# A change to a kernel

A Trainium2 kernel in raw Bass. Each change is traced through the code before it is run; then its result is given, and at the end why.

## The inputs

From the reference program:

~~~python
kernel_name = 'mk_seq_postln_d2_jaxref_r8_c44c4c'
~~~

The reference program's inputs, by name, type and shape:

~~~text
L0_attn_x: float32 [4, 512, 128]
L0_attn_Wq: float32 [128, 512]
L0_attn_Wkv: float32 [128, 1024]
L0_attn_Wout: float32 [512, 128]
L0_attn_lambda_q1: float32 [32]
L0_attn_lambda_k1: float32 [32]
L0_attn_lambda_q2: float32 [32]
L0_attn_lambda_k2: float32 [32]
L0_attn_gamma: float32 [64]
L0_ffn_input_patterns: float32 [1024, 128]
L0_ffn_process_input_weights: float32 [512, 1024]
L0_ffn_process_values: float32 [512, 64]
L0_ffn_output_input_weights: float32 [1024, 64]
L0_ffn_output_patterns: float32 [1024, 128]
L1_attn_W_in: float32 [128, 384]
L1_attn_b_in: float32 [384]
L1_attn_W_out: float32 [128, 128]
L1_attn_b_out: float32 [128]
L1_attn_gamma: float32 [128]
L1_attn_beta: float32 [128]
L1_ffn_router_w: float32 [8, 128]
L1_ffn_w_fc: float32 [8, 512, 128]
L1_ffn_w_proj: float32 [8, 128, 512]
L1_ffn_shared_fc: float32 [512, 128]
L1_ffn_shared_proj: float32 [128, 512]
~~~

## The kernel

This version passes the check below. Parts that the changes do not touch are left out, as marked.

~~~python
from contextlib import ExitStack
import math
import numpy as np
import concourse.bass as bass
from concourse import mybir
F32 = mybir.dt.float32
F16 = mybir.dt.float16
ALU = mybir.AluOpType
ACT = mybir.ActivationFunctionType
AX = mybir.AxisListType
P = 128
D = 128
B = 4
S = 512
# ... lines 15 to 25 left out
N_IN, N_PROC, N_OUT, D_PV = 1024, 512, 1024, 64
# ... lines 27 to 33 left out
    def __init__(self, eng, sem, base=0):
        self.eng, self.sem, self.base, self.n = eng, sem, base, 0
# ... lines 36 to 39 left out
class Plan0:
    LEAD, TURN = 2, 4
    def __init__(self):
        self.G, self.N = 4 * B, 32 * B
        self.first = [("qk", 0), ("qk", 1), ("v", 0, 0), ("v", 0, 1)]
        self.order, self.extra = list(self.first), {}
# ... lines 46 to 74 left out
def attention0(nc, M):
    A, PS = Plan0(), M.PS
# ... lines 77 to 81 left out
    def sem(name):
        return ctx.enter_context(nc.semaphore(f"l0_{name}"))
    with ctx:
# ... lines 85 to 106 left out
        ms = sem("ms")
# ... lines 108 to 113 left out
        def part(g, low, k):
            return M.qk[:, g % 2, low, k, :]
# ... lines 116 to 119 left out
        def _(sp):
# ... lines 121 to 141 left out
        def _(pe):
            def slot(use):
                last = A.last_user(use)
                if last is not None:
                    if last[0] == "sc":
                        pe.wait_ge(exp_done, last[1] + 1)
                    elif last[0] == "qk":
                        pe.wait_ge(lo_done, last[1] + 1)
                    else:
                        pe.wait_ge(v_out, 2 * last[1] + last[2] + 1)
                return A.bank(use)
            def project(use):
                bank = slot(use)
                if use[0] == "qk":
                    g = use[1]
                    b, hp = g // 4, g % 4
                    pe.wait_ge(x_in[b], 16)
                    if g == 0:
                        pe.wait_ge(w_first, 16)
                    elif g == 1:
                        pe.wait_ge(w_in, 16 * (M.n_l0 + 1))
                    for k in range(2):
                        mm = pe.matmul(PS[:, bank + k, :], M.Wqk[:, hp, k, :], M.xT[:, b * S:(b + 1) * S], start=True, stop=True)
                else:
                    b, half = use[1:]
                    pe.wait_ge(x_in[b], 16)
                    for i in range(2):
                        t = b * S + (2 * half + i) * P
                        mm = pe.matmul(PS[:, bank + i, :], M.xT[:, t:t + P], M.Wv[:], start=True, stop=True)
                mm.then_inc(projected, 1)
# ... lines 172 to 187 left out
            def product(g, kt):
# ... lines 189 to 195 left out
                for j in range(2):
                    mm = pe.matmul(PS[64 * j:64 * j + 64, 7, :], M.V0[b % 2][:, kt, P * hp + DV0 * j:P * hp + DV0 * (j + 1)],
                                   M.turned[:, g % 2, j, kt, :], start=(kt == 0), stop=(kt == 3), skip_group_check=True)
                mm.then_inc(pv_done, 1)
            for use in A.first:
                project(use)
            for n in range(-A.LEAD, END + 8):
# ... lines 203 to 209 left out
                if n == N + A.TURN + 1:
# ... lines 211 to 216 left out
                    for i, b in enumerate((0, 1, 2)):
# ... lines 218 to 221 left out
                        for h in range(H0 // 2):
                            mm = pe.matmul(PS[32 * h:32 * h + 32, 4, :], M.blk[:, 32 * b:32 * b + 32], M.sqb[b][:, h, :],
                                           start=(b == 0), stop=(b == 2), skip_group_check=True)
                    mm.then_inc(ms, 1)
                if n in A.extra:
                    project(A.extra[n])
        @block.scalar
        def _(act):
            def high(use):
                g, bank = use[1], A.bank(use)
                act.wait_ge(projected, A.count[use])
                if g >= 2:
                    act.wait_ge(stack_in[(g - 2) % 4], 96 * ((g - 2) // 4 + 1))
                nc.scalar.activation(M.qk[:, g % 2, 0], PS[:, bank:bank + 2, :], ACT.Copy, scale=scale).then_inc(hi_done, 1)
# ... lines 236 to 254 left out
            for use in A.first:
                if use[0] == "qk":
                    high(use)
            act.wait_ge(own, 2)
            nc.scalar.activation(M.lams[:, 2:4], M.lams[:, 0:2], ACT.Exp).then_inc(lam_e, 1)
            for n in range(END + 9):
# ... lines 261 to 263 left out
                if use is not None and use[0] == "qk":
                    high(use)
# ... lines 266 to 268 left out
                if n == N + 1:
                    act.wait_ge(scored, N)
                    act.wait_ge(o_out, 8)
                    nc.scalar.activation(M.sqb[1], M.o[:, :, S:2 * S], ACT.Square).then_inc(sq_act, 1)
                if n == N + A.TURN:
# ... lines 274 to 276 left out
                    act.wait_ge(ms, 1)
# ... lines 278 to 284 left out
        def _(dve):
            def low(use):
                g, bank = use[1], A.bank(use)
                dve.wait_ge(hi_done, g + 1)
                if g >= 2:
                    dve.wait_ge(stack_in[(g - 2) % 4], 96 * ((g - 2) // 4 + 1))
                nc.vector.scalar_tensor_tensor(out=M.qk[:, g % 2, 1], in0=PS[:, bank:bank + 2, :], scalar=scale,
                                               in1=M.qk[:, g % 2, 0], op0=ALU.mult, op1=ALU.subtract).then_inc(lo_done, 1)
# ... lines 293 to 313 left out
            def join(n):
                dve.wait_ge(factor, n // 2 + 1)
                a, c = (M.Pr[:, (2 * n + i) % PRING, :] for i in range(2))
                nc.vector.scalar_tensor_tensor(out=a, in0=c, scalar=M.cc[:, n % 8:n % 8 + 1], in1=a,
                                               op0=ALU.mult, op1=ALU.add).then_inc(joined, 1)
            link = Links(dve, own)
            low(("qk", 0))
# ... lines 321 to 323 left out
            link(nc.vector.tensor_reduce(M.lams[:, 0:2], M.lamp[:], AX.X, ALU.add))
            low(("qk", 1))
# ... lines 326 to 331 left out
            link(nc.vector.tensor_scalar(M.nlam[:], M.lams[:, 4:5], -LAMBDA_INIT, None, ALU.add))
            for n in range(N + 1):
# ... lines 334 to 340 left out
                if use is not None:
                    if use[0] == "qk":
                        low(use)
# ... lines 344 to 351 left out
            for b in (0, 2):
                dve.wait_ge(o_out, 4 * b + 4)
                o = M.o[:, :, b * S:(b + 1) * S]
                nc.vector.tensor_tensor(M.sqb[b], o, o, ALU.mult).then_inc(prep, 1)
            dve.wait_ge(M.pre, 16 * M.n_pre)
            nc.vector.tensor_scalar(M.pat16[:, 0, :], M.patT, WSCALE, None, ALU.mult).then_inc(prep, 1)
            for h in range(H0 // 2):
                nc.vector.tensor_scalar(M.Wout[:, h, :], M.Wout[:, h, :], M.gam0[:, 0:1], 1.0 - LAMBDA_INIT, ALU.mult, ALU.mult)
            dve.wait_ge(prep, 4)
            nc.vector.scalar_tensor_tensor(out=M.pat16[:, 1, :], in0=M.patT, scalar=WSCALE, in1=M.pat16[:, 0, :],
                                           op0=ALU.mult, op1=ALU.subtract).then_inc(prep, 1)
            dve.wait_ge(roots, 2)
            nc.vector.tensor_tensor(M.inv[0], M.inv[0], M.s1T, ALU.add).then_inc(prep, 1)
# ... lines 365 to 395 left out
def attention1(nc, M):
    A, PS = Plan1(), M.PS
# ... lines 398 to 400 left out
    def sem(name):
        return ctx.enter_context(nc.semaphore(f"l1_{name}"))
    with ctx:
# ... lines 404 to 428 left out
        def _(sp):
# ... lines 430 to 454 left out
        def _(pool):
            def turn(nb, i, out, own, split):
# ... lines 457 to 462 left out
                nc.gpsimd.tensor_tensor(a, a, r, ALU.add).then_inc(own, 1)
# ... lines 464 to 473 left out
            def take_v(nb):
# ... lines 475 to 479 left out
                nc.gpsimd.tensor_tensor(
# ... lines 481 to 483 left out
                    ALU.add).then_inc(v_in, 1)
# ... lines 485 to 499 left out
            nc.gpsimd.tensor_tensor(M.x[:], M.x[:], M.x[:], ALU.add).then_inc(doubled, 1)
            pool.wait_ge(doubled, 2)
            nc.gpsimd.tensor_tensor(M.x[:], M.x[:], M.bo[:].rearrange("p (o d) -> p o d", o=1).broadcast_to([P, NT, D]),
                                    ALU.add)
            take_v(3)
        @block.tensor
        def _(pe):
# ... lines 507 to 524 left out
            def project(n):
                nb, i = A.early[n]
                bank, taken = A.early_bank(n)
                if taken:
                    pe.wait_ge(proj_out, taken)
                xb = M.xT[:, nb * S:(nb + 1) * S]
                if i < 4:
                    w_ = (M.WinR if i % 2 else M.Win)[:, (i // 2) * D:(i // 2 + 1) * D]
                    mm = pe.matmul(PS[:, bank, :], w_, xb, start=True, stop=True)
                else:
                    for c in range(4):
                        mm = pe.matmul(PS[:, bank, c * D:(c + 1) * D], xb[:, c * P:(c + 1) * P], M.Win[:, 2 * D:3 * D],
                                       start=True, stop=True)
                mm.then_inc(projected, 1)
# ... lines 539 to 546 left out
            def product(k):
# ... lines 548 to 555 left out
                for j in range(J):
                    h = w * J + j
                    mm = pe.matmul(PS[32 * j:32 * j + 32, 7, :], M.V1[b % 2][:, kt, 32 * h:32 * h + 32],
                                   M.Pr[:, (J * k + j) % RING, :], start=(kt == 0), stop=(kt == 3), skip_group_check=True)
                mm.then_inc(pv_done, 1)
            def warm(n, bank):
                for _ in range(n):
                    pe.matmul(PS[:, bank, :], M.wh[:, 0, 0:P], M.wl[:, 0, :], start=True, stop=True)
            for n in range(3):
                project(n)
# ... lines 566 to 568 left out
            for n in range(10):
# ... lines 570 to 573 left out
                project(n + 3)
            for j in range(J):
# ... lines 576 to 579 left out
                if j < 3:
                    project(13 + j)
# ... lines 582 to 604 left out
        def _(act):
            def exp(k, j):
                n = J * k + j
                act.wait_ge(st_ready, n + 1)
                if j == 0 and k >= 4:
                    act.wait_ge(pv_done, k - 3)
                nc.scalar.activation(M.Pr[:, n % RING, :], PS[:, 4 + n % 3, :], ACT.Exp, scale=A.scale).then_inc(exp_done, 1)
            def take_output(g):
                act.wait_ge(pv_done, 4 * (g + 1))
                b, w = g // W, g % W
                if b and w == 0:
                    act.wait_ge(k_split, B - 1)
                    if b >= 2:
                        act.wait_ge(v_in, b + 1)
                nc.scalar.activation(M.o[:, w, b * S:(b + 1) * S], PS[:, 7, :], ACT.Copy).then_inc(o_evac, 1)
            def take_projection(n):
                nb, i = A.early[n]
                act.wait_ge(projected, n + 1)
                if (nb, i) == (1, 4):
                    act.wait_ge(v_in, 1)
                src = PS[:, A.early_bank(n)[0], :]
                if i < 4:
                    col = (0, 2, 1, 3)[i]
                    nc.scalar.activation(raw(nb, i), src, ACT.Identity, bias=M.bqk[:, col:col + 1]).then_inc(proj_out, 1)
                else:
                    nc.scalar.activation(raw(nb, i), src, ACT.Copy).then_inc(proj_out, 1)
            for n in range(13):
                take_projection(n)
            for j in range(J):
                exp(0, j)
                if j < 3:
                    take_projection(13 + j)
            for k in range(K):
                for j in range(J):
                    if k + 1 < K:
                        exp(k + 1, j)
                    if k % 4 == 0 and k and j == 0:
                        take_output(k // 4 - 1)
            take_output(G - 1)
        @block.vector
        def _(dve):
            def reduce(use):
                g, qt, pair = use[1:]
                bank = A.bank(use)
                dve.wait_ge(ready, A.place[use] + 1)
                cols = M.negm[:, g % 2, 8 * pair:8 * pair + 8].rearrange("p (j q) -> p j q", q=4)[:, :, qt]
                nc.vector.tensor_reduce(cols, PS[:, bank:bank + 2, :], AX.X, ALU.max, negate=True).then_inc(freed, 1)
            def take_row(use):
                g = use[1]
                dve.wait_ge(ready, A.place[use] + 1)
                if g >= 2:
                    dve.wait_ge(max_in[g % 2], 16 * (g // 2))
                nc.vector.tensor_copy(M.mrow[g % 2][0:4 * J, :], PS[0:4 * J, A.bank(use), 0:P]).then_inc(freed, 1)
            for use in A.order[:A.step[0]]:
                if use[0] == "sm":
                    reduce(use)
                else:
                    take_row(use)
            for k in range(K):
                for use in A.slots(k):
                    if use[0] == "sm":
                        reduce(use)
                    elif use[0] == "turn":
                        take_row(use)
def spread(ap, n):
    p, a = ap.shape
    return ap.rearrange("p (a o) -> p a o", o=1).broadcast_to([p, a, n])
def l0_output(nc, M):
    PS = M.PS
    HP = H0 // 2
    NTI = N_IN // P
    I32 = mybir.dt.int32
    ctx = ExitStack()
    def sem(name):
        return ctx.enter_context(nc.semaphore(f"out0_{name}"))
    with ctx:
        own = sem("own")
        sq = sem("sq")
        ms = sem("ms")
        rms = sem("rms")
        inv = sem("inv")
# ... lines 686 to 691 stand in the diff
        yT = sem("yT")
        yT_c = sem("yT_c")
        y = sem("y")
        x1 = sem("x1")
        x1T = sem("x1T")
        x_hi = sem("x_hi")
        x_lo = sem("x_lo")
        acts = sem("acts")
        gelu = sem("gelu")
        block = ctx.enter_context(nc.Block())
        @block.sync
        def _(sp):
            M.load_ffn(sp)
        @block.vector
        def _(dve):
            link = Links(dve, own)
            def cut_rest(i):
                dve.wait_ge(cut_hi, i + 1)
                nc.vector.scalar_tensor_tensor(out=M.rest[i], in0=M.cut[i][:, 0, :], scalar=M.blk[:, 128:129], in1=M.inv[i],
                                               op0=ALU.mult, op1=ALU.add).then_inc(rest, 1)
            def stack_parts(i):
                dve.wait_ge(rest, i + 1)
                dve.wait_ge(cut_mid, i + 1)
                nc.vector.scalar_tensor_tensor(out=M.invs[i], in0=M.cut[i][:, 1, :], scalar=M.blk[:, 129:130], in1=M.rest[i],
                                               op0=ALU.mult, op1=ALU.add).then_inc(stacked, 1)
            def invert_last():
                dve.wait_ge(rms, 1)
# ... lines 719 to 739 stand in the diff
                for i in range(3):
                    link(nc.vector.scalar_tensor_tensor(out=u, in0=r, scalar=-0.5, in1=v, op0=ALU.mult, op1=ALU.mult))
                    link(nc.vector.tensor_tensor(u, u, r, ALU.mult))
                    link(nc.vector.scalar_tensor_tensor(out=r, in0=u, scalar=1.5, in1=r, op0=ALU.add, op1=ALU.mult))
                for t in range(TPB):
                    i = TPB * b + t
                    ins = nc.vector.tensor_scalar(M.x[:, i, :], M.x[:, i, :], M.mv[:, t, 0:1], M.rstd[:, t:t + 1],
                                                  ALU.subtract, ALU.mult)
                ins.then_inc(x1, 1)
            def low(b):
                dve.wait_ge(x_hi, b + 1)
                nc.vector.tensor_tensor(M.x16[:, 1, b * S:(b + 1) * S], PS[:, 7, :], M.x16[:, 0, b * S:(b + 1) * S],
                                        ALU.subtract).then_inc(x_lo, 1)
            cut_rest(0)
# ... lines 754 to 770 stand in the diff
                if i:
                    act.wait_ge(inv, 1)
                nc.scalar.activation(M.cut[i][:, 0, :], M.inv[i], ACT.Copy).then_inc(cut_hi, 1)
            def middle(i):
                act.wait_ge(rest, i + 1)
                nc.scalar.activation(M.cut[i][:, 1, :], M.rest[i], ACT.Copy).then_inc(cut_mid, 1)
            high(0)
            middle(0)
            nc.scalar.activation(M.sqb[B - 1], M.o[:, :, (B - 1) * S:B * S], ACT.Square).then_inc(sq, 1)
            act.wait_ge(ms, 1)
            nc.scalar.activation(M.inv[1], PS[:, 4, :], ACT.Sqrt).then_inc(rms, 1)
            def take_yT(b):
# ... lines 783 to 804 stand in the diff
                for h in range(first, last):
# ... lines 806 to 865 stand in the diff
    NTI, NTP, NTO = N_IN // P, N_PROC // P, N_OUT // P
    NC = 2 * NX
    LV, CD = 8, 15
    ctx = ExitStack()
    def sem(name):
        return ctx.enter_context(nc.semaphore(f"ffn_{name}"))
    with ctx:
        own = sem("own")
        zeroed = sem("zeroed")
        compared = sem("compared")
        counted = sem("counted")
        equal = sem("equal")
        greater = sem("greater")
        ranked = sem("ranked")
        rep = sem("rep")
        made = sem("made")
        taken = sem("taken")
        PART, LIN, REPT, AGG, LIN3, RES = range(1, 7)
        PART_C, REPT_C, AGG_C, RES_C = range(1, 5)
        lin_g = sem("lin_g")
        rx = sem("rx")
        turning = sem("turning")
        turned = sem("turned")
        high_done = sem("high_done")
        split = sem("split")
        pmax = sem("pmax")
        pexp = sem("pexp")
        prow = sem("prow")
        act3 = sem("act3")
        spreadb = sem("spread")
        var = sem("var")
        std = sem("std")
        std_z = sem("std_z")
        xn = sem("xn")
        xnT = sem("xnT")
        xnT_c = sem("xnT_c")
        w_in = [sem(f"w_in{i}") for i in range(M.NSTAGE)]
        w_hi = sem("w_hi")
        w_lo = sem("w_lo")
        l1_in = sem("l1_in")
        block = ctx.enter_context(nc.Block())
        @block.sync
        def _(sp):
            for c in range(NC):
                if c == M.NSTAGE:
                    M.load_l1(sp, l1_in)
                if c >= M.NSTAGE:
                    sp.wait_ge(w_lo, c - M.NSTAGE + 1)
                M.load_chunk(sp, c).then_inc(w_in[c % M.NSTAGE], 16)
            sp.wait_ge(l1_in, 16 * M.n_l1)
            for n, (dst, parts) in enumerate(M.sides):
                sp.wait_ge(split, n + 1)
                for r, i in enumerate(parts):
                    sp.dma_start(dst[0][r::4, 0, :], M.qk[0::4, 0, i, 0, :]).then_inc(M.set_in[0], 16)
        @block.gpsimd
        def _(pool):
            nc.gpsimd.memset(M.colb[:], 0.0).then_inc(zeroed, 1)
            nc.gpsimd.memset(M.eps2[:], EPS_LN * EPS_LN).then_inc(zeroed, 1)
            pool.wait_ge(made, LIN3)
            nc.gpsimd.memset(M.V[:], 0.0).then_inc(zeroed, 1)
            pool.wait_ge(zeroed, 3)
            nc.gpsimd.memset(M.V[:].rearrange("p k (h e) -> p k h e", e=32)[:, :, :, DH1], 1.0)
        @block.tensor
        def _(pe):
            def count(base):
                for l in range(LV):
                    pe.wait_ge(compared, base + l + 1)
                    for n in range(NTI):
                        mm = pe.matmul(PS[:, 4, 0:B * CD], M.ones16, M.cmp[:, n].rearrange("p b c -> p (b c)"),
                                       start=(n == 0), stop=(n == NTI - 1))
                    mm.then_inc(counted, 1)
            def rank(i):
                pe.wait_ge(equal, i)
                out = PS[:, 5, 0:NTI * B].rearrange("p (n b) -> p n b", b=B)
                pe.matmul(out, M.tri16, M.eq16[:], start=True, stop=False, skip_group_check=True)
                for n in range(NTI - 1):
                    pe.matmul(out[:, n + 1:NTI], M.ones16, M.eq16[:, n:n + 1].broadcast_to([P, NTI - 1 - n, B]),
                              start=False, stop=False, skip_group_check=True)
                pe.wait_ge(greater, i)
                pe.matmul(out, M.ones16, M.gts[:].rearrange("p (o b) -> p o b", o=1).broadcast_to([P, NTI, B]),
                          start=False, stop=True, skip_group_check=True).then_inc(ranked, 1)
# ... lines 947 to 949 left out
            for n in range(NTI):
                j = n % 4
                mm = pe.matmul(PS[32 * j:32 * j + 32, 0, :], M.colb[:, n, :], M.piwT[:, n, :], start=(n < 4), stop=(n >= 4),
                               skip_group_check=True)
# ... lines 954 to 972 left out
            for n in range(NTO):
                j = n % 4
                mm = pe.matmul(PS[32 * j:32 * j + 32, 3, 0:D], M.colb[:, n, :], M.opat[:, n, :], start=(n < 4), stop=(n >= 4),
                               skip_group_check=True)
# ... lines 977 to 981 left out
            def turn_x(b):
                pe.wait_ge(xn, b + 1)
                if b >= 2:
                    pe.wait_ge(xnT_c, b - 1)
                for t in range(TPB):
                    mm = pe.transpose(PS[:, 4 + b % 2, t * P:(t + 1) * P], M.xn[b][:, t, :], M.ident[:])
                mm.then_inc(xnT, 1)
            turn_x(0)
# ... lines 990 to 995 left out
            turn_x(1)
            turn_x(2)
            pe.wait_ge(var, B)
            pe.wait_ge(w_lo, NC)
            for _ in range(10):
                pe.matmul(PS[:, 2, :], M.wh[:, 0, 0:P], M.wl[:, 0, :], start=True, stop=True)
            turn_x(3)
        @block.scalar
        def _(act):
            def high(first, last):
                for c in range(first, last):
                    act.wait_ge(w_in[c % M.NSTAGE], 16 * (c // M.NSTAGE + 1))
                    nc.scalar.activation(M.wh[:, c, :], M.wst[:, c % M.NSTAGE, :], ACT.Copy, scale=WSCALE).then_inc(w_hi, 1)
            high(0, 8)
# ... lines 1010 to 1013 left out
            high(8, 10)
# ... lines 1015 to 1017 left out
            high(10, 14)
# ... lines 1019 to 1024 left out
            high(14, NC)
# ... lines 1026 to 1039 left out
            def norm(b):
                act.wait_ge(rx, b + 1)
                for t in range(TPB):
                    i = TPB * b + t
                    ins = nc.scalar.activation(M.xn[b][:, t, :], M.x[:, i, :], ACT.Identity, scale=M.rx[:, i:i + 1],
                                               bias=M.nbx[:, i:i + 1])
                ins.then_inc(xn, 1)
# ... lines 1047 to 1050 left out
            norm(0)
            root(1)
            take(0)
            norm(1)
            root(2)
            norm(2)
# ... lines 1057 to 1059 left out
            norm(3)
# ... lines 1061 to 1065 left out
        def _(dve):
            link = Links(dve, own)
            def low(c):
                if c < NC:
                    dve.wait_ge(w_hi, c + 1)
                    nc.vector.scalar_tensor_tensor(out=M.wl[:, c, :], in0=M.wst[:, c % M.NSTAGE, :], scalar=WSCALE,
                                                   in1=M.wh[:, c, :], op0=ALU.mult, op1=ALU.subtract).then_inc(w_lo, 1)
            def over(ap, n):
                return ap.rearrange("p (b o) -> p b o", o=1).broadcast_to([P, B, n])
            def select(x, k, i, scale, lows, wait):
                base = LV * (i - 1)
                xb = x.rearrange("p n (b o) -> p n b o", o=1).broadcast_to([P, NTI, B, CD])
                first = M.digits[:, 0, :].bitcast(F32)
                def compare(cand, l):
                    nc.vector.tensor_tensor(M.cmp[:], xb, cand, ALU.is_ge).then_inc(compared, 1)
                    if l >= wait:
                        low(lows + l - wait)
                    dve.wait_ge(counted, base + l + 1)
                def reached(weight, out):
                    link(nc.vector.tensor_scalar(M.hit[:], PS[:, 4, 0:B * CD], float(k), weight, ALU.is_ge, ALU.mult))
                    with nc.allow_low_precision(reason="a digit in place is a whole number of at most 15 times a power of two"):
                        link(nc.vector.tensor_reduce(out, M.hit[:].rearrange("p (b c) -> p b c", c=CD), AX.X, ALU.add))
                compare(first.rearrange("p (a b c) -> p a b c", a=1, b=1).broadcast_to([P, NTI, B, CD]), 0)
# ... lines 1089 to 1097 left out
                for l in range(1, LV):
                    cand = M.cand[:].bitcast(F32).rearrange("p (n b) c -> p n b c", n=1).broadcast_to([P, NTI, B, CD])
# ... lines 1100 to 1102 left out
                    if l >= wait:
                        low(lows + l - wait)
# ... lines 1105 to 1109 left out
                bound = M.word[:].bitcast(F32).rearrange("p (n b) -> p n b", n=1).broadcast_to([P, NTI, B])
                nc.vector.tensor_tensor(M.eq16[:], x, bound, ALU.is_equal).then_inc(equal, 1)
                link(nc.vector.tensor_tensor(M.gt16[:], x, bound, ALU.is_gt))
                with nc.allow_low_precision(reason="counts of at most 8"):
                    nc.vector.tensor_reduce(M.gts[:], M.gt16[:].rearrange("p n b -> p b n"), AX.X, ALU.add).then_inc(greater, 1)
                dve.wait_ge(ranked, i)
                dve.wait_ge(equal, i)
                link(nc.vector.scalar_tensor_tensor(out=M.pick[:], in0=PS[:, 5, 0:NTI * B].rearrange("p (n b) -> p n b", b=B),
                                                    scalar=float(k), in1=M.eq16[:], op0=ALU.is_lt, op1=ALU.mult))
                link(nc.vector.tensor_tensor(M.pick[:], M.pick[:], M.gt16[:], ALU.add))
# ... lines 1120 to 1124 left out
            for c in range(5, 9):
                low(c)
# ... lines 1127 to 1136 left out
            link(nc.vector.tensor_reduce(M.tops[:, 9:10], M.rowb[:], AX.X, ALU.add))
            link(nc.vector.reciprocal(M.tops[:, 10:11], M.tops[:, 9:10]))
            nc.vector.tensor_scalar(M.rowb[:], M.rowb[:], M.tops[:, 10:11], None, ALU.mult).then_inc(prow, 1)
            for c in range(9, 13):
                low(c)
            dve.wait_ge(act3, 1)
            select(M.act3[:], K_OUT, 2, 1.0, 13, 0)
            def add(b):
# ... lines 1145 to 1147 left out
                link(nc.vector.tensor_tensor(x, x, row, ALU.add))
# ... lines 1149 to 1161 left out
            def rotate(i, n, bank, out):
                dve.wait_ge(turning, 2 * i + n + 1)
                return nc.vector.scalar_tensor_tensor(out=out[n], in0=PS[:, bank, :], scalar=M.bqk[:, i + 2 * n:i + 2 * n + 1],
                                                      in1=(M.cos, M.sin)[n][:], op0=ALU.add, op1=ALU.mult)
            def join(i, ins, out):
                link(ins)
                nc.vector.tensor_tensor(out[0], out[0], out[1], ALU.add).then_inc(turned, 1)
# ... lines 1169 to 1172 left out
            add(0)
            factors(0)
            add(1)
            factors(1)
            add(2)
# ... lines 1178 to 1180 left out
            add(3)
# ... lines 1182 to 1189 left out
class Plan2:
# ... lines 1191 to 1195 left out
    def tile(u, first):
        i, r = divmod(u - first, TPB)
# ... lines 1198 to 1207 left out
def experts(nc, M):
    A, PS = Plan2(), M.PS
# ... lines 1210 to 1212 left out
    def sem(name):
        return ctx.enter_context(nc.semaphore(f"moe_{name}"))
    with ctx:
# ... lines 1216 to 1243 left out
        def _(pe):
            def turn_o(t):
                last = t - 2 if t < TPB else t - 1
                if last >= 0:
                    pe.wait_ge(cx, last + 1)
# ... lines 1249 to 1251 left out
            def turn_cx(t):
                pe.wait_ge(cx, t + 1)
                last = t - 2 if t < TPB else t - 1
                if last >= 0:
                    pe.wait_ge(cxT_c, last + 1)
# ... lines 1257 to 1259 left out
            def project_cx(t):
                pe.wait_ge(cxT_c, t + 1)
                last = t - 2 if t < TPB else t - 1
                if last >= 0:
                    pe.wait_ge(y_added, last + 1)
# ... lines 1265 to 1278 left out
            def hidden(n):
# ... lines 1280 to 1286 left out
                xh, xl = M.xTh[:, b * S:(b + 1) * S], M.xTl[:, b * S:(b + 1) * S]
                out = PS[:, n % A.HB, :]
                pe.matmul(out, M.fch[:, cols], xh, start=True, stop=False)
                pe.matmul(out, M.fch[:, cols], xl, start=False, stop=False)
                pe.matmul(out, M.fcl[:, cols], xh, start=False, stop=True).then_inc(h_ready, 1)
            def project(n):
                u, f, e = n % U, n % NF, n // NF
                if f == 0 and e >= A.OB:
                    pe.wait_ge(o_free, e - A.OB + 1)
                pe.wait_ge(lo_done, n + 1)
                hh, hl = M.hh[n % A.Q], M.hl[n % A.Q]
                w = u * D
                for t in range(TPB):
                    out = PS[:, 3 + e % A.OB, t * D:(t + 1) * D]
                    cols = slice(t * P, (t + 1) * P)
                    pe.matmul(out, hh[:, cols], M.prh[:, w:w + D], start=(f == 0 and t == 0), stop=False,
                              skip_group_check=True)
                    pe.matmul(out, hh[:, cols], M.prl[:, w:w + D], start=False, stop=False, skip_group_check=True)
                    mm = pe.matmul(out, hl[:, cols], M.prh[:, w:w + D], start=False, stop=(f == NF - 1 and t == TPB - 1),
                                   skip_group_check=True)
                mm.then_inc(p_done, 1)
# ... lines 1308 to 1319 left out
            for n in range(N):
                if n + A.LEAD < N:
                    hidden(n + A.LEAD)
                project(n)
# ... lines 1324 to 1336 left out
        def _(act):
# ... lines 1338 to 1355 left out
            for n in range(N):
# ... lines 1357 to 1363 left out
                nc.scalar.activation(M.sq[n % A.SB], M.r[n % A.RB], ACT.Square).then_inc(sq_done, 1)
# ... lines 1365 to 1377 left out
        def _(pool):
            for n in range(N):
# ... lines 1380 to 1382 left out
                nc.gpsimd.tensor_copy(M.hh[n % A.Q], M.sq[n % A.SB]).then_inc(hi_done, 1)
        @block.vector
        def _(dve):
# ... lines 1386 to 1394 left out
            def add(t):
                dve.wait_ge(y, t + 1)
                nc.vector.tensor_tensor(M.x[:, t, :], M.x[:, t, :], PS[:, A.y_bank(t), 0:D], ALU.add).then_inc(y_added, 1)
            class Norm:
# ... lines 1399 to 1406 left out
                def step(self):
# ... lines 1408 to 1410 left out
                    link(nc.vector.scalar_tensor_tensor(out=self.r, in0=self.u, scalar=1.5, in1=self.r,
                                                        op0=ALU.add, op1=ALU.mult))
                def guess(self):
# ... lines 1414 to 1416 left out
                    link(nc.vector.tensor_scalar(self.v, self.mv[:, :, 1], EPS_LN, None, ALU.add))
                    link(nc.vector.tensor_scalar(self.r.bitcast(I32), self.v.bitcast(I32), -0.5, 1597463007.0,
                                                 ALU.mult, ALU.add))
# ... lines 1420 to 1432 left out
            def weigh(b, part):
# ... lines 1434 to 1443 left out
                elif part == 1:
                    dve.wait_ge(lexp, b + 1)
                    link(nc.vector.tensor_reduce(one, prob, AX.X, ALU.add))
# ... lines 1447 to 1452 left out
                elif part == 3:
                    link(nc.vector.tensor_tensor(M.gt[:], M.gt[:], M.eq[:], ALU.add))
                    link(nc.vector.tensor_reduce(kept, M.gt[:], AX.X, ALU.add))
                    link(nc.vector.scalar_tensor_tensor(out=kept, in0=kept, scalar=1.5, in1=prob, op0=ALU.is_lt, op1=ALU.mult))
                else:
                    link(nc.vector.tensor_reduce(one, kept, AX.X, ALU.add))
# ... lines 1459 to 1462 left out
            def combine(e):
# ... lines 1464 to 1466 left out
                for t in range(TPB):
                    prev = M.acc[b % 2][:, t, :] if i else M.x[:, TPB * b + t, :]
                    ins = nc.vector.scalar_tensor_tensor(out=M.acc[b % 2][:, t, :], in0=PS[:, 3 + e % A.OB, t * D:(t + 1) * D],
                                                         scalar=M.comb[:, TPB * b + t, i:i + 1], in1=prev,
                                                         op0=ALU.mult, op1=ALU.add)
# ... lines 1472 to 1477 left out
            def finish(b):
                if b >= 2:
                    dve.wait_ge(y_out[b % 2], 16 * (b // 2))
                after.scale(lambda t: M.y[b % 2][:, t, :], acc_of(b), y_ready)
            link(nc.vector.memset(M.comb[:], 1.0 / WSCALE))
            divide(0)
            for t in range(TPB):
                if t + 1 < TPB:
                    divide(t + 1)
                add(t)
# ... lines 1488 to 1495 left out
            for n in range(N):
# ... lines 1497 to 1500 left out
                nc.vector.tensor_tensor(M.hl[n % A.Q], M.sq[n % A.SB], M.hh[n % A.Q], ALU.subtract).then_inc(lo_done, 1)
# ... lines 1502 to 1506 left out
                if b:
# ... lines 1508 to 1514 left out
                    elif u == 15:
                        finish(b - 1)
                if n >= NF + 1 and u % NF == 1:
                    combine(n // NF - 1)
                if b + 1 < B:
                    if A.tile(u, 2) is not None:
                        divide(TPB * (b + 1) + A.tile(u, 2))
                    if A.tile(u, 8) is not None:
                        add(TPB * (b + 1) + A.tile(u, 8))
# ... lines 1524 to 1544 left out
            finish(B - 1)
        @block.sync
        def _(sp):
# ... lines 1548 to 1554 left out
def build(nc, I, out, debug=None):
    M = Memory()
    M.out_dram = out
    with ExitStack() as ctx:
# ... lines 1559 to 1562 left out
        M.PS = ctx.enter_context(nc.psum_tensor("PS", [P, 8, BANK], F32))
        M.xT_dram = I["xT"]
        M.x = sb("x_tokens", [P, NT, D])
        M.xT = sb("x_transposed", [P, T])
        M.ident = sb("ident", [P, P])
        M.eps = sb("eps", [P, 1])
        M.stats = sb("stats", [P, NT, 6])
        M.mv = sb("mv", [P, NT, 2])
        M.std = sb("std", [P, NT])
        M.rstd = sb("rstd", [P, NT])
        M.Qs = sb("q_stack", [P, NQK, S], F16)
        M.Ks = sb("k_stack", [P, NQK, S], F16)
        M.Pr = sb("exp_ring", [P, PRING, S])
        M.qk = sb("qk_parts", [P, 2, 4, 2, S], F16)
        M.V = sb("V", [P, 4, 512])
        M.Vn = sb("V_next", [P, 4, 512])
        M.negm = sb("neg_max", [P, 2, 16])
        M.mrow = [sb(f"max_row{i}", [16, P], F16) for i in range(2)]
        M.actsum = sb("actsum", [P, N_IN // P, B])
        M.ffn_in = ctx.enter_context(nc.semaphore("ffn_in"))
        M.pre = ctx.enter_context(nc.semaphore("out0_in"))
        M.set_in = [ctx.enter_context(nc.semaphore(f"l1_set_in{i}")) for i in range(2)]
        M.stack_in = [ctx.enter_context(nc.semaphore(f"l1_stack_in{i}")) for i in range(B)]
        M.piwT = M.qk[:].rearrange("p h a b c -> p (h a b c)").bitcast(F32).rearrange("p (n c) -> p n c", c=N_PROC)
        with ExitStack() as l0:
# ... lines 1588 to 1605 left out
            M.pat16 = sb0("pat_halves", [P, 2, N_IN], F16)
            M.blk, M.spread = sb0("blk", [P, 4 * 32 + 2]), sb0("spread", [P, B, H0 // 2, P], mybir.dt.bfloat16)
            M.Wout = M.Wv[:].rearrange("p (h n) -> p h n", n=D)
            stacks = [a[:].rearrange("p a b -> p (a b)").bitcast(F32) for a in (M.Qs, M.Ks)]
            M.sqb = [stacks[b // 2][:, 2048 * (b % 2):2048 * (b % 2 + 1)].rearrange("p (h q) -> p h q", h=4) for b in range(B)]
            vn, vv = (v[:].rearrange("p a b -> p (a b)") for v in (M.V, M.Vn))
            M.patT, M.oiwT = vn[:, 0:N_IN], vn[:, N_IN:2 * N_IN]
            def load_output(sp):
                pairs = [(M.x[:], I["x"].rearrange("(t p) d -> p t d", p=P)), (M.gam0[:], I["gamma0"]),
                         (M.Wout, I["Wout"].rearrange("(h p) n -> p h n", p=P)), (M.patT, I["patT"]), (M.blk[:], I["blk"]),
# ... lines 1616 to 1626 left out
            M.yT = [spare[:, 512 * i:512 * i + 512] for i in range(2)]
            M.x16 = spare[:, 4096:4096 + T].bitcast(F16).rearrange("p (k t) -> p k t", k=2)
# ... lines 1629 to 1642 left out
        if debug == "x1":
            return M
        with ExitStack() as l1:
# ... lines 1646 to 1703 left out
            with ExitStack() as l1a:
# ... lines 1705 to 1718 left out
                with ExitStack() as po:
# ... lines 1720 to 1730 left out
                    M.sq = [ring[:, (3 + i) * S:(4 + i) * S] for i in range(Plan2.SB)]
# ... lines 1732 to 1740 left out
def kernel(**inputs):
# ... lines 1742 to 1764 left out
    blk = np.zeros((P, 4 * 32 + 2), np.float32)
    by_set = blk[:, 0:128].reshape(2, DV0, B, 4, 2 * B)
# ... lines 1767 to 1770 left out
    blk[:, 128] = np.where(row_set == 0, 0.0, -1.0)
    blk[:, 129] = np.where(row_set == 2, -1.0, 0.0)
# ... lines 1773 to 1789 left out
    arrays = {
        "x": laid(x), "xT": laid(x.T),
        "Wqk": laid(np.stack([by_chunk(row("L0_attn_Wq")), by_chunk(Wkv[:, :512])], axis=2)), "Wv": laid(Wkv[:, 512:]),
        "spread": spread_rows,
         "Wout": row("L0_attn_Wout"),
# ... lines 1795 to 1808 left out
        "ident": np.eye(P, dtype=np.float32), "eps": np.full((P, 1), EPS_LN, np.float32), "blk": blk, "sel": sel, "digits": digits, "counters": counters,
# ... lines 1810 to 1822 left out
~~~

## The check

Each version is built for the chip and then run in the instruction-level simulator with its race detector on. The run must end, and the outputs must be finite and agree with the reference within bounds. A version can fail by a data race, a semaphore race, a deadlock, NaN or inf, wrong values, a read of memory that it has not written, or a refusal by the build. The simulator fills memory that was never written with NaN and refuses most reads of bytes that still belong to an earlier tile.

## Change 1, to the kernel above

~~~diff
--- before.py
+++ after.py
@@ -686,6 +686,7 @@
         cut_hi = sem("cut_hi")
         cut_mid = sem("cut_mid")
         rest = sem("rest")
+        y_taken = sem("y_taken")
         stacked = sem("stacked")
         spr = sem("spr")
         normed = sem("normed")
@@ -719,21 +720,23 @@
                 link(nc.vector.tensor_tensor(M.inv[1], M.inv[1], M.s1T, ALU.add))
                 nc.vector.reciprocal(M.inv[1], M.inv[1]).then_inc(inv, 1)
                 dve.wait_ge(inv, 1)
-            def norm(b):
-                for h in range(HP):
+            def norm(b, first=0, last=HP):
+                for h in range(first, last):
                     o = M.o[:, h, b * S:(b + 1) * S]
                     dve.wait_ge(spr, HP * b + h + 1)
                     nc.vector.tensor_tensor(o, o, PS[:, 2 + h % 2, :], ALU.mult).then_inc(normed, 1)
-            def finish(b):
+            def begin(b):
                 x = M.x[:, TPB * b:TPB * (b + 1), :]
                 dve.wait_ge(y, b + 1)
-                link(nc.vector.tensor_tensor(x, x, PS[:, 5, :].rearrange("p (t d) -> p t d", d=D), ALU.add))
+                nc.vector.tensor_tensor(x, x, PS[:, 5, :].rearrange("p (t d) -> p t d", d=D), ALU.add).then_inc(y_taken, 1)
+                dve.wait_ge(y_taken, b + 1)
                 for t in range(TPB):
                     ins = nc.vector.bn_stats(M.stats[:, t, :], M.x[:, TPB * b + t, :])
                 link(ins)
                 for t in range(TPB):
                     ins = nc.vector.bn_aggr(M.mv[:, t, :], M.stats[:, t, :])
                 link(ins)
+            def finish(b):
                 v, r, u = M.std[:, 0:TPB], M.rstd[:, 0:TPB], M.std[:, TPB:2 * TPB]
                 link(nc.vector.tensor_scalar(v, M.mv[:, 0:TPB, 1], EPS_LN, None, ALU.add))
                 link(nc.vector.tensor_scalar(r.bitcast(I32), v.bitcast(I32), -0.5, 1597463007.0, ALU.mult, ALU.add))
@@ -754,17 +757,24 @@
             stack_parts(0)
             norm(0)
             norm(1)
-            for b in range(B):
-                finish(b)
-                if 1 <= b and b + 1 < B:
-                    norm(b + 1)
-                if b == 1:
-                    cut_rest(1)
-                low(b)
-                if b == 0:
-                    invert_last()
-                if b == 1:
-                    stack_parts(1)
+            begin(0)
+            finish(0)
+            begin(1)
+            low(0)
+            finish(1)
+            norm(2)
+            low(1)
+            invert_last()
+            cut_rest(1)
+            begin(2)
+            finish(2)
+            stack_parts(1)
+            norm(3, 0, 2)
+            low(2)
+            norm(3, 2)
+            begin(3)
+            finish(3)
+            low(3)
         @block.scalar
         def _(act):
             def high(i):
@@ -783,22 +793,25 @@
                 act.wait_ge(yT, b + 1)
                 nc.scalar.activation(M.yT[b % 2], PS[:, 6, :], ACT.Copy).then_inc(yT_c, 1)
             take_yT(0)
+            take_yT(1)
             for b in range(B):
-                if b + 1 < B:
-                    take_yT(b + 1)
                 act.wait_ge(x1T, b + 1)
                 nc.scalar.activation(M.x16[:, 0, b * S:(b + 1) * S], PS[:, 7, :], ACT.Copy).then_inc(x_hi, 1)
-                if b == 1:
-                    middle(1)
                 for n in range(NTI):
+                    if b == 1 and n == 3:
+                        take_yT(2)
+                    if b == 1 and n == 5:
+                        high(1)
+                    if b == 1 and n == 7:
+                        middle(1)
+                    if b == 2 and n == 5:
+                        take_yT(3)
                     i = b * NTI + n
                     act.wait_ge(acts, i + 1)
                     if i >= 2:
                         act.wait_ge(gelu, i - 1)
                     nc.scalar.activation(M.junk[i % 2], PS[:, i % 2, :], ACT.Gelu, scale=1.0 / WSCALE,
                                          accum_out=M.actsum[:, n, b:b + 1]).then_inc(gelu, 1)
-                if b == 0:
-                    high(1)
         @block.tensor
         def _(pe):
             def spread_factors(b, first=0, last=HP):
@@ -806,60 +819,87 @@
                     if HP * b + h >= 2:
                         pe.wait_ge(normed, HP * b + h - 1)
                     pe.matmul(PS[:, 2 + h % 2, :], M.spread[:, b, h, :], M.invs[b // 3], start=True, stop=True).then_inc(spr, 1)
-            def project(b):
-                if b >= 1:
+            def project(b, h):
+                if h == 0 and b >= 1:
                     pe.wait_ge(yT_c, b)
-                for h in range(HP):
-                    pe.wait_ge(normed, HP * b + h + 1)
-                    mm = pe.matmul(PS[:, 6, :], M.Wout[:, h, :], M.o[:, h, b * S:(b + 1) * S],
-                                   start=(h == 0), stop=(h == HP - 1))
-                mm.then_inc(yT, 1)
+                pe.wait_ge(normed, HP * b + h + 1)
+                mm = pe.matmul(PS[:, 6, :], M.Wout[:, h, :], M.o[:, h, b * S:(b + 1) * S],
+                               start=(h == 0), stop=(h == HP - 1))
+                if h == HP - 1:
+                    mm.then_inc(yT, 1)
             def turn_y(b):
                 pe.wait_ge(yT_c, b + 1)
                 if b >= 1:
-                    pe.wait_ge(x1, b)
+                    pe.wait_ge(y_taken, b)
                 for t in range(TPB):
                     mm = pe.transpose(PS[:, 5, t * P:(t + 1) * P], M.yT[b % 2][:, t * P:(t + 1) * P], M.ident[:])
                 mm.then_inc(y, 1)
-            pe.wait_ge(stacked, 1)
-            spread_factors(0)
-            pe.wait_ge(sq, 1)
-            for h in range(HP):
-                mm = pe.matmul(PS[32 * h:32 * h + 32, 4, :], M.blk[:, 32 * (B - 1):32 * B], M.sqb[B - 1][:, h, :],
-                               start=True, stop=True, skip_group_check=True)
-            mm.then_inc(ms, 1)
-            project(0)
-            spread_factors(1, 0, 2)
-            turn_y(0)
-            for b in range(B):
-                if b + 1 < B:
-                    spread_factors(b + 1, 2)
-                    project(b + 1)
+            def turn_x(b):
                 pe.wait_ge(x1, b + 1)
                 if b >= 1:
                     pe.wait_ge(x_lo, b)
                 for t in range(TPB):
                     mm = pe.transpose(PS[:, 7, t * P:(t + 1) * P], M.x[:, TPB * b + t, :], M.ident[:])
                 mm.then_inc(x1T, 1)
-                if b + 1 < B:
-                    turn_y(b + 1)
-                xh, xl = (M.x16[:, i, b * S:(b + 1) * S] for i in range(2))
-                for n in range(NTI):
-                    i = b * NTI + n
-                    if n == NTI - 2 and b + 2 < B:
-                        if b + 2 == B - 1:
-                            pe.wait_ge(stacked, 2)
-                        spread_factors(b + 2, 0, 2)
-                    if i >= 2:
-                        pe.wait_ge(gelu, i - 1)
-                    ph, pl = (M.pat16[:, k, n * P:(n + 1) * P] for k in range(2))
-                    if n == 0:
-                        pe.wait_ge(x_hi, b + 1)
-                    pe.matmul(PS[:, i % 2, :], ph, xh, start=True, stop=False)
-                    pe.matmul(PS[:, i % 2, :], pl, xh, start=False, stop=False)
-                    if n == 0:
-                        pe.wait_ge(x_lo, b + 1)
-                    pe.matmul(PS[:, i % 2, :], ph, xl, start=False, stop=True).then_inc(acts, 1)
+            def pattern(b, n):
+                i = b * NTI + n
+                xh, xl = (M.x16[:, k, b * S:(b + 1) * S] for k in range(2))
+                ph, pl = (M.pat16[:, k, n * P:(n + 1) * P] for k in range(2))
+                if i >= 2:
+                    pe.wait_ge(gelu, i - 1)
+                if n == 0:
+                    pe.wait_ge(x_hi, b + 1)
+                pe.matmul(PS[:, i % 2, :], ph, xh, start=True, stop=False)
+                pe.matmul(PS[:, i % 2, :], pl, xh, start=False, stop=False)
+                if n == 0:
+                    pe.wait_ge(x_lo, b + 1)
+                pe.matmul(PS[:, i % 2, :], ph, xl, start=False, stop=True).then_inc(acts, 1)
+            for _ in range(14):
+                pe.matmul(PS[:, 7, :], M.pat16[:, 0, 0:P], M.pat16[:, 1, 0:S], start=True, stop=True)
+            pe.wait_ge(stacked, 1)
+            spread_factors(0)
+            project(0, 0)
+            project(0, 1)
+            spread_factors(1, 0, 1)
+            project(0, 2)
+            spread_factors(1, 1, 2)
+            project(0, 3)
+            pe.wait_ge(sq, 1)
+            for h in range(HP):
+                mm = pe.matmul(PS[32 * h:32 * h + 32, 4, :], M.blk[:, 32 * (B - 1):32 * B], M.sqb[B - 1][:, h, :],
+                               start=True, stop=True, skip_group_check=True)
+            mm.then_inc(ms, 1)
+            turn_y(0)
+            spread_factors(1, 2)
+            for h in range(HP):
+                project(1, h)
+            spread_factors(2, 0, 2)
+            turn_y(1)
+            turn_x(0)
+            for n in range(NTI):
+                pattern(0, n)
+            spread_factors(2, 2)
+            turn_x(1)
+            for h in range(HP):
+                project(2, h)
+            for n in range(NTI):
+                pattern(1, n)
+                if n == 3:
+                    turn_y(2)
+            pe.wait_ge(stacked, 2)
+            spread_factors(3, 0, 2)
+            turn_x(2)
+            for n in range(NTI):
+                pattern(2, n)
+                if n == 0:
+                    spread_factors(3, 2)
+                if n in (1, 2, 3, 4):
+                    project(3, n - 1)
+                if n == 6:
+                    turn_y(3)
+            turn_x(3)
+            for n in range(NTI):
+                pattern(3, n)
             pe.wait_ge(M.ffn_in, 16 * M.n_ffn)
 def ffn(nc, M):
     PS = M.PS
~~~

### Trace

1. The hunks in order.
 - A semaphore `y_taken` is added.
 - DVE: `norm` takes a range of h. `finish` is split into `begin` (bank 5, `M.x`, `M.stats`, `M.mv`) and `finish` (`M.std`, `M.rstd`, `M.x`).
 - DVE: the batch loop is unrolled, with `invert_last`, `cut_rest(1)`, `stack_parts(1)` and the second part of `norm(3)` moved.
 - ACT: `take_yT(0..1)` come first, `take_yT(2)`/`(3)`, `high(1)` and `middle(1)` sit inside the gelu loop.
 - PE: `project(b, h)` is per h (bank 6), and `turn_y` waits on `y_taken` (bank 5). `turn_x` (bank 7) and `pattern` (banks 0, 1) become functions, 14 warm matmuls into bank 7 are added, and the schedule is unrolled.

2. Warm matmuls. They read `M.pat16[:, 0, 0:P]` and `M.pat16[:, 1, 0:S]`, both F16 in a `[P, 2, N_IN]` tile. Who wrote them? Attention0 wrote half 0 with `tensor_scalar` and half 1 with `scalar_tensor_tensor`, in the block before. Is the block edge an order? `high(0)` on ACT reads `M.inv[0]`, last changed by DVE in that earlier block, with no wait at all, so the passing version already depends on that edge. The output is 512 fp32 columns, one bank. The next writer of bank 7 is `turn_x(0)` on PE itself, and MATMULs complete in program order. No reader comes between.

3. Opening on PE, with HP = 4. Spreads 0 and 1 are free, 2 waits `normed` 1, 3 waits 2. `project(0,0)` needs 1 and `project(0,1)` needs 2. Spread 4 needs 3, `project(0,2)` 3, spread 5 needs 4, `project(0,3)` 4. DVE runs `norm(0)` then `norm(1)`, each h needing `spr` HP*b+h+1, so each is fed. The spread of index k waits `normed` k-1, so the DVE read of index k-2 from that same bank is complete. Does interleaving break the group in bank 6? Spreads write banks 2 and 3 only, and `start` clears bits only in its own bank.

4. `sq` and `ms`: ACT issues the square before `act.wait_ge(ms, 1)`, and PE waits `sq` 1 before the ms matmuls. ACT then takes `yT` 1. `turn_y(0)` needs `yT_c` 1, then spreads 6 and 7 wait `normed` 5 and 6. `project(1,0)` waits `yT_c` 1, which frees bank 6. `yT` reaches 2 and ACT's `take_yT(1)` passes. Spreads 8 and 9 wait `normed` 7 and 8, already due from `norm(1)`. `turn_y(1)` needs `yT_c` 2 and `y_taken` 1.

5. Bank 5. `turn_y(b)` used to wait `x1` b, now `y_taken` b. The only reader of bank 5 is the add carrying `.then_inc(y_taken, 1)`, so b completed adds cover the overwrite. The in-place result is read by `bn_stats` only after `dve.wait_ge(y_taken, b + 1)`. The removed link is replaced by that wait, and DVE is the sole incrementer.

6. Suspicion: `begin(1)` now follows `finish(0)` directly, and its `bn_aggr` overwrites `M.mv`, which the unlinked `tensor_scalar` of `finish(0)` reads. Earlier, `low(0)` waited through PE and ACT. Now `begin(1)` waits for its own add (`y_taken` 2), issued after those reads. The Trainium skill's PSUM page states VectorE's queue is strict FIFO, and the add's completion therefore comes after the reads; the `link(ins)` after four `bn_stats` uses the same property. `M.stats` was last read by a linked `bn_aggr`. `low(0)` then sits between `begin(1)` and `finish(1)`, but touches only bank 7 and x16.

7. Batch 0 onwards. `finish(0)` gives `x1` 1, then `turn_x(0)` gives `x1T` 1, and ACT, past both takes, gives `x_hi` 1. DVE's `begin(1)` waits `y` 2, which PE raised before `turn_x(0)`, so `low(0)` is reached and `x_lo` is 1. Patterns 0 to 7 wait `gelu` i-1, at most 6. Spreads 10 and 11 need `normed` 9 and 10. `norm(2)` gets those from spreads 8 and 9, issued before. `turn_x(1)` needs `x1` 2, raised by `finish(1)` ahead of `norm(2)`, and `x_lo` 1, which closes both readers of bank 7 because `low` waits `x_hi`.

8. Batch 1, the knot of three engines. `project(2,·)` needs `normed` 9 to 12 and gives `yT` 3. DVE takes `low(1)` on `x_hi` 2, then `invert_last` on `rms` 1, then blocks in `cut_rest(1)` for `cut_hi` 2. ACT runs gelu 8 to 10, then `take_yT(2)` with `yT` 3 ready. PE after pattern i=11 (`gelu` 10, met by i=9) waits `yT_c` 3, given before gelu 11. ACT reaches n=5 after gelu 12, which needs pattern i=12 only; `high(1)` finds `inv` 1. DVE gives `rest` 2. ACT n=7 `middle(1)` takes it and gives `cut_mid` 2. DVE `begin(2)` needs `y` 3, given after pattern 11; `finish(2)` gives `x1` 3, and `stack_parts(1)` gives `stacked` 2. PE waits for that after pattern i=15 (`gelu` 14, met by i=13 before n=7). No cycle.

9. Batch 2. Spreads 12 and 13 need `normed` 11 and 12, both past. `norm(3, 0, 2)` takes `spr` 13 and 14. `turn_x(2)` needs `x1` 3 and `x_lo` 2. `low(2)` needs `x_hi` 3, so pattern i=16 gets `x_lo` 3. Spreads 14 and 15 wait `normed` 13 and 14. `norm(3, 2)` gets `spr` 15 and 16. `project(3,0)` to `(3,3)` go after n=1..4 with `normed` 13 to 16, `yT` 4. ACT waits for it before gelu i=21; PE's i=22 waits `gelu` 21, which is i=20, done. `turn_y(3)` after n=6 needs `yT_c` 4 and `y_taken` 3.

10. Tail: `begin(3)` takes `y` 4, `x1` is 4, `turn_x(3)` needs `x_lo` 3, `low(3)` needs `x_hi` 4, patterns 24 to 31 follow. All 16 spreads, 16 project steps and 32 patterns occur once.

11. Overwrites of `M.yT`: `take_yT(2)` reuses buffer 0, read by `turn_y(0)`. It waits `yT` 3 from a PE matmul issued later than `turn_y(0)`. `take_yT(3)` likewise comes after `turn_y(1)`. `norm(3)` writes `M.o`, squared by ACT; PE took `sq` before raising `spr` 13.

12. Aliases of `cut`, `rest`, `invs` and `junk` lie in lines left out. Spreads 0 to 11 all use `invs[0]` and 12 up use `invs[1]` after `stacked` 2. Writes of x16 for batch 2 still come after `stacked` 2 through `turn_x(2)`. ACT writes of junk and reads of `cut[1]` already overlapped before the change. Nothing printed gives a conflict.

13. No printed line gives a cycle, an uncovered overwrite or a changed value; sums keep their order within each bank. The riskiest new access is `bn_aggr` over `M.mv` in `begin(1)`, closed by `dve.wait_ge(y_taken, b + 1)`. A pass is expected, with the unseen aliases as the remaining doubt.

Verdict before the run: it passes the check (chance of passing: 90 in 100).

### Result

The version passed the check. It also gave the right result on a Trainium2 chip.

## Why change 1 passed

A near version deadlocked:

~~~text
DeadlockException: Deadlock detected!
simulate(): machine quiescent with 29 timeline(s) still parked — deadlock:
  core 0 I-3599: parked on SemWait { wait: SyncWait { sync_type: semaphore, id: 150, ant_name: Some("out0_spr"), wait_mode: sem_ge_imm, wait_value: Some(15), wait_reg: None }, receive_overhead_ns: 7 }
  core 0 I-3716: parked on SemWait { wait: SyncWait { sync_type: semaphore, id: 159, ant_name: Some("out0_acts"), wait_mode: sem_ge_imm, wait_value: Some(17), wait_reg: None }, receive_overhead_ns: 4 }
[cut]
~~~

From that version to this one:

~~~diff
--- before.py
+++ after.py
@@ -721,6 +721,6 @@
                 nc.vector.reciprocal(M.inv[1], M.inv[1]).then_inc(inv, 1)
                 dve.wait_ge(inv, 1)
-            def norm(b):
-                for h in range(HP):
+            def norm(b, first=0, last=HP):
+                for h in range(first, last):
                     o = M.o[:, h, b * S:(b + 1) * S]
                     dve.wait_ge(spr, HP * b + h + 1)
@@ -770,6 +770,7 @@
             finish(2)
             stack_parts(1)
-            norm(3)
+            norm(3, 0, 2)
             low(2)
+            norm(3, 2)
             begin(3)
             finish(3)
~~~

The tightest place is batch 2's start, where DVE and PE feed each other. PE's `pattern(2, 0)` has i = 16 and, before its third matmul, executes `pe.wait_ge(x_lo, b + 1)`, which is `x_lo` 3. Only after it does PE issue `spread_factors(3, 2)`, whose two matmuls raise `spr` to 15 and 16. DVE raises `x_lo` 3 in `low(2)`. `norm(3, 0, 2)` needs only `spr` 13 and 14, which PE raises before `turn_x(2)`, so `low(2)` is reached. `norm(3, 2)` then takes 15 and 16.

In the near version the whole `norm(3)` stood ahead of `low(2)`. At h = 2 it waits for HP*3 + 2 + 1 = 15. The message shows that wait: `out0_spr` at 15, on DVE by the code. It also shows `out0_acts` at 17, ACT's gelu wait for i = 16. The third party, PE at `x_lo` 3, is likely among the lines cut; it closes the cycle.

The deciding rule comes from the code: each engine runs its own program in order, so a wait placed ahead of the increment that its producer needs never ends. The message confirms it. This version passed in the simulator and gave the right result on the chip.

The trace in hindsight. The forecast was right. Step 9 decided it: `norm(3, 0, 2)` takes `spr` 13 and 14, then `low(2)` frees pattern i = 16, then spreads 14 and 15 feed `norm(3, 2)`. It did not say that the split itself prevents a cycle, and step 13 named `bn_aggr` over `M.mv` as the riskiest place instead. Step 12 rests on left-out aliases of `cut`, `rest`, `invs` and `junk`; the pass settles that doubt for this schedule in the simulator, and the chip's output was right in its own run. Step 2's reliance on the block edge holds in the same way.

To carry over. When a hand-unrolled schedule moves part of a producer's work behind another matmul, list every wait of the consumer's loop by value and check that no increment the producer needs first stands behind a later trip of that loop; split the loop where it does.
